# A change to a kernel

A Trainium2 kernel in raw Bass for eight cores. Each change is traced through the code before it is run; then its result is given, and at the end why.

## The inputs

From the reference program:

~~~python
kernel_name = 'mk_macaron_d2_jaxref_1024_58c4aa'
~~~

The reference program's inputs, by name, type and shape, before any split over the cores:

~~~text
L0_attn_x: float32 [8, 2048, 1024]
L0_attn_Wq: float32 [1024, 1024]
L0_attn_Wk: float32 [1024, 1024]
L0_attn_Wv: float32 [1024, 1024]
L0_attn_Wo: float32 [1024, 1024]
L0_ffn_cn_w1: float32 [1024, 1024]
L0_ffn_cn_b1: float32 [1024]
L0_ffn_cn_w2: float32 [1024, 512]
L0_ffn_cn_b2: float32 [512]
L0_ffn_cn_w3: float32 [512, 256]
L0_ffn_cn_b3: float32 [256]
L0_ffn_cn_w4: float32 [256, 1]
L0_ffn_cn_b4: float32 [1]
L0_ffn_gc_w1: float32 [1024, 512]
L0_ffn_gc_b1: float32 [512]
L0_ffn_gc_w2: float32 [512, 256]
L0_ffn_gc_b2: float32 [256]
L0_ffn_gc_w3: float32 [256, 1]
L0_ffn_gc_b3: float32 [1]
L0_ffn_adaptive_range: float32 [1]
L1_attn_wq: float32 [1024, 1024]
L1_attn_bq: float32 [1024]
L1_attn_wk: float32 [1024, 1024]
L1_attn_bk: float32 [1024]
L1_attn_wv: float32 [1024, 1024]
L1_attn_bv: float32 [1024]
L1_attn_wo: float32 [1024, 1024]
L1_attn_bo: float32 [1024]
L1_ffn_W_fc: float32 [4096, 1024]
L1_ffn_ln_w: float32 [4096]
L1_ffn_ln_b: float32 [4096]
L1_ffn_W_proj: float32 [1024, 4096]
~~~

## The kernel

This version passes the check below. Parts that the changes do not touch are left out, as marked.

~~~python
import math
import numpy as np
import ml_dtypes
import concourse.bass as bass
import concourse.mybir as mybir
from concourse.alu_op_type import AluOpType as ALU
from concourse.bass_utils import run_bass_kernel_spmd
F32 = mybir.dt.float32
BF16 = mybir.dt.bfloat16
FP8 = mybir.dt.float8e4
AF = mybir.ActivationFunctionType
AX = mybir.AxisListType
NCORES = 8
SEQ = 2048
D = 1024
NCH = 8
HEADS = 16
HD = 64
GRP = 512
NGRP = 4
# ... lines 21 to 95 left out
class Sig:
    def __init__(self, nc, name, counts):
        self.sem = nc.alloc_semaphore(name)
# ... lines 99 to 102 left out
    def up(self, *key):
        self.n += 1
        self.new[key] = self.n
        return self.sem, 1
    def dma(self, *key):
        self.n += 16
        self.new[key] = self.n
        return self.sem, 16
    def at(self, *key):
        return 1 if self.old is None else self.old[key]
def own(inst, sig):
    inst._wait_ge(sig.sem, sig.n)
    return inst
# ... lines 116 to 119 left out
class Kern:
    def __init__(self, counts):
        nc = bass.Bass("TRN2", target_bir_lowering=False)
        self.nc = nc
        self.T, self.V, self.S, self.G, self.Q = nc.tensor, nc.vector, nc.scalar, nc.gpsimd, nc.sync
# ... lines 125 to 128 left out
        names = ["rg", "a1c", "a1cs0", "a1cs1", "a1xs0", "a1xs1", "a1xs2", "a1xs3", "a1xl0", "a1xl1", "a1xl2", "a1xl3", "a1x",
                 "a1wo", "a1rw", "a1pj", "a1sq", "a1ro", "a1rt", "a1nb", "a1nba", "a1sc", "a1exp", "a1msk", "a1pv",
                 "a1ln", "a1rr", "a1cp", "a1ov", "lx_b", "lx_sq", "lx_st", "lx_row", "lx_var", "lx_inv", "lx_n",
                 "f0w_cn1", "f0w_cn2", "f0w_cn3", "f0w_gc1t", "f0w_gc2t", "f0wrep", "f0xl0", "f0xl1", "f0xl2", "f0xl3",
                 "f0fl0", "f0fl1", "f0fl2", "f0fl3", "f0st0", "f0st1", "f0st2", "f0st3", "f0gx", "f0gmm", "f0gt", "f0gf",
                 "f0uv", "f0u", "f0v", "f0h1", "f0h2mm", "f0h2", "f0h3mm", "f0h3", "f0zmm", "f0th", "f0row", "f0r", "f0b",
# ... lines 135 to 141 stand in the diff
            self.sigs[n] = Sig(nc, n, counts)
# ... lines 143 to 147 left out
    def declare_io(self):
# ... lines 149 to 152 left out
        T("xT", [D, SEQ])
        d["y"] = nc.dram_tensor("y", [D, SEQ], F32, kind="ExternalOutput")
# ... lines 155 to 163 left out
        d["xs_a"] = nc.dram_tensor("xs_a", [D, SEQ], F32, kind="Internal")
        d["xs_b"] = nc.dram_tensor("xs_b", [D, SEQ], F32, kind="Internal")
        d["lnxs"] = nc.dram_tensor("lnxs", [D, SEQ], BF16, kind="Internal")
        d["wfcq_d"] = nc.dram_tensor("wfcq_d", [D, 4096], FP8, kind="Internal")
        d["wprq_d"] = nc.dram_tensor("wprq_d", [4096, D], FP8, kind="Internal")
        for k, v in make_consts().items():
            d[k] = nc.inline_tensor(v, k)
    def alloc(self):
        nc = self.nc
        self.off = (int(nc.sbuf_base) + 31) // 32 * 32
        self.sb = {}
        so = {}
        def at(name, shape, dtype, off=None):
            nbytes = int(np.prod(shape[1:])) * {BF16: 2, FP8: 1, F32: 4}[dtype]
            if off is None:
                off = self.off
                self.off = off + ((nbytes + 31) // 32) * 32
            self.sb[name] = nc.alloc_sbuf_tensor_at(name, list(shape), dtype, offset=off).ap()
            so[name] = off
# ... lines 183 to 213 left out
        r1 = self.off
        K = 1024
# ... lines 216 to 219 left out
        at("f0xb", [128, NCH, GRP], BF16, off=r1 + 88 * K)
        at("f0xsq", [128, NCH, GRP], BF16, off=r1 + 56 * K)
        at("cn1", [128, NCH, D], BF16, off=r1 + 96 * K)
        at("cn1n", [128, 4, D], BF16, off=r1 + 112 * K)
        at("cn2", [128, NCH, 512], BF16, off=r1 + 120 * K)
        at("cn3", [128, 4, 256], BF16, off=r1 + 128 * K)
        for i in range(2):
            at(f"f0pre{i}", [128, 2, GRP], BF16, off=r1 + (130 + 2 * i) * K)
            at(f"f0h1b{i}", [128, NCH, GRP], BF16, off=r1 + (150 + 8 * i) * K)
            at(f"f0h2b{i}", [128, 4, GRP], BF16, off=r1 + (166 + 4 * i) * K)
# ... lines 230 to 235 stand in the diff
        at("gc1t", [128, NCH, 512], BF16, off=r1 + 174 * K)
# ... lines 237 to 246 left out
        at("f0gh2", [128, 2], BF16, off=o + 1216)
# ... lines 248 to 255 stand in the diff
        at("a0wk", [128, NCH, D], BF16, off=r1 + 112 * K)
        at("a0P", [128, 16, GRP], BF16, off=r1 + 96 * K)
# ... lines 258 to 266 stand in the diff
        at("gacc", [128, 64], F32, off=r1 + 168 * K)
# ... lines 268 to 270 left out
        at("a0xb", [128, NCH, GRP], BF16, off=r1 + 176 * K)
        at("a0xsq", [128, NCH, GRP], BF16, off=r1 + 184 * K)
# ... lines 273 to 294 stand in the diff
        for i in range(2):
# ... lines 296 to 298 left out
        at("a1xn", [128, NCH, GRP], BF16, off=r1 + 152 * K)
# ... lines 300 to 307 stand in the diff
        at("a1qsq1", [128, GRP], BF16, off=r1 + 150 * K)
# ... lines 309 to 317 left out
    def sp_init(self):
        s, Q, sb, d = self.s, self.Q, self.sb, self.d
        for src, t in CONSTS:
            Q.dma_start(sb[t], d[src].ap()).then_inc(*s["cld"].dma(t))
        Q.dma_start(sb["bvst"], d["l1bv"].ap()).then_inc(*s["cld"].dma("all"))
        Q.wait_ge(s["bvcast"].sem, s["bvcast"].at())
    def dve_init(self):
        s, V, sb = self.s, self.V, self.sb
# ... lines 326 to 328 left out
        bv = sb["srow"].bitcast(BF16)[0:1, 0:D]
# ... lines 330 to 333 left out
    def pe_init(self):
        s, T, sb = self.s, self.T, self.sb
        T.wait_ge(s["bvcast"].sem, s["bvcast"].at())
        T.wait_ge(s["cld"].sem, s["cld"].at("all"))
        bv = sb["srow"].bitcast(BF16)[0:1, 0:D]
        for ng in range(2):
            T.matmul(self.pbig[:, ng * 512:(ng + 1) * 512], sb["ones_row"], bv[:, ng * 512:(ng + 1) * 512],
# ... lines 341 to 347 stand in the diff
        if call == "a":
# ... lines 349 to 352 left out
        gs = sb["gsc"]
        V.tensor_scalar(sb["f0s"][:, 0:1], gs[:, 0:1], 0.5, None, ALU.mult).then_inc(*s["f0wrep"].up(call, 4))
        V.tensor_scalar(sb["f0s"][:, 1:2], gs[:, 1:2], 0.5, None, ALU.mult).then_inc(*s["f0wrep"].up(call, 5))
        V.tensor_scalar(sb["f0s"][:, 2:3], gs[:, 2:3], 0.3, None, ALU.mult).then_inc(*s["f0wrep"].up(call, 6))
        V.tensor_scalar(sb["f0s"][:, 3:4], gs[:, 2:3], -0.7, 0.1, ALU.mult, ALU.add).then_inc(*s["f0wrep"].up(call, 7))
        V.wait_ge(s["f0w_cn1"].sem, s["f0w_cn1"].at(call))
# ... lines 359 to 374 stand in the diff
            elif t < 3:
                Q.wait_ge(s["f0pre"].sem, s["f0pre"].at(call, 9, 3))
            else:
                Q.wait_ge(s["f0pre"].sem, s["f0pre"].at(call, 11, 3))
            Q.dma_start(self.sb[f"f0fx{t}"], src[:, :, t * GRP:(t + 1) * GRP]).then_inc(*s[f"f0fl{t}"].dma(call))
        for t in range(NGRP):
            Q.wait_ge(s["f0fin"].sem, s["f0fin"].at(call, t, 3))
            Q.dma_start(dst[:, :, t * GRP:(t + 1) * GRP], self.sb[f"f0fx{t}"]).then_inc(*s[f"f0st{t}"].dma(call))
        for t in range(NGRP):
            Q.wait_ge(s[f"f0st{t}"].sem, s[f"f0st{t}"].at(call))
    def pe_f0_xst(self, call, t):
        s, T, sb = self.s, self.T, self.sb
        T.wait_ge(s["lx_b"].sem, s["lx_b"].at(call, t))
# ... lines 388 to 396 left out
    def pe_f0_uv(self, call, t, m):
        s, T, sb, pbig = self.s, self.T, self.sb, self.pbig
        xn = sb["xn"][:, :, t * GRP:(t + 1) * GRP]
# ... lines 400 to 402 left out
            T.wait_ge(s["lx_n"].sem, s["lx_n"].at(call, t, 3))
            if t == 0:
                T.wait_ge(s["f0w_cn1"].sem, s["f0w_cn1"].at(call))
# ... lines 406 to 423 left out
        s, T, sb = self.s, self.T, self.sb
# ... lines 425 to 442 left out
        s, T, sb = self.s, self.T, self.sb
# ... lines 444 to 458 left out
        s, T, sb = self.s, self.T, self.sb
# ... lines 460 to 470 left out
        s, T, sb = self.s, self.T, self.sb
# ... lines 472 to 522 left out
        s, S, sb = self.s, self.S, self.sb
        S.wait_ge(s["lx_b"].sem, s["lx_b"].at(call, t))
# ... lines 525 to 529 left out
        s, S, sb = self.s, self.S, self.sb
# ... lines 531 to 534 left out
        s, S, sb, pbig = self.s, self.S, self.sb, self.pbig
# ... lines 536 to 542 left out
        s, S, sb = self.s, self.S, self.sb
# ... lines 544 to 546 left out
            S.wait_ge(s["f0pre"].sem, s["f0pre"].at(call, i, m // 2))
# ... lines 548 to 550 left out
        s, S, sb = self.s, self.S, self.sb
# ... lines 552 to 556 left out
        s, S, sb = self.s, self.S, self.sb
# ... lines 558 to 561 left out
                S.wait_ge(s["lx_n"].sem, s["lx_n"].at(call, 3, 3))
        S.wait_ge(s["f0h3mm"].sem, s["f0h3mm"].at(call, i, m))
        S.activation(sb["f0h3b"][:, m, :], self.f0_bank(i, "h3", m), AF.Gelu, bias=sb["bias_cn3"][:, m:m + 1]).then_inc(*s["f0h3"].up(call, i, m))
    def act_f0_th(self, call, i):
        s, S, sb = self.s, self.S, self.sb
# ... lines 567 to 572 left out
        dst = sb["f0be"][:, t, :] if cyc == 0 else sb["tmpa"]
        S.activation(dst, self.pb[7], AF.Tanh, bias=sb["f0s"][:, 0:1], scale=0.5).then_inc(*s["f0th"].up(call, i))
    def act_f0_gc(self, call, k):
        s, S, sb = self.s, self.S, self.sb
# ... lines 577 to 642 left out
    def dve_f0_cast(self, call, t):
        s, V, sb = self.s, self.V, self.sb
        V.wait_ge(s[f"f0xl{t}"].sem, s[f"f0xl{t}"].at(call))
# ... lines 646 to 652 stand in the diff
        if t:
            V.wait_ge(s["lx_n"].sem, s["lx_n"].at(call, t - 1, 3))
        V.tensor_scalar(sb["tmpb"], self.pb[6], 1.0 / D, None, ALU.mult).then_inc(*s["lx_row"].up(call, t, "mu"))
        own(V.tensor_tensor(sb["tmpa"], sb["tmpb"], sb["tmpb"], ALU.mult), s["lx_row"]).then_inc(*s["lx_row"].up(call, t, "sq"))
# ... lines 657 to 663 stand in the diff
        m22 = sb["m2b"].unsqueeze(1).to_broadcast([128, 2, GRP])
        for k in range(4):
            V.tensor_tensor(xn[:, 2 * k:2 * k + 2, :], xt[:, 2 * k:2 * k + 2, :], inv2, ALU.mult).then_inc(*s["lx_n"].up(call, t, "x", k))
        V.wait_ge(s["lx_n"].sem, s["lx_n"].n)
        for k in range(4):
            V.tensor_tensor(xn[:, 2 * k:2 * k + 2, :], xn[:, 2 * k:2 * k + 2, :], m22, ALU.subtract).then_inc(*s["lx_n"].up(call, t, k))
        own(V.reduce_sum(sb["f0gp"][:, t, :], xn, AX.X), s["lx_n"]).then_inc(*s["f0gx"].up(call, t))
    def dve_f0_u(self, call, t, m):
        s, V, sb = self.s, self.V, self.sb
# ... lines 673 to 675 left out
        s, V, sb = self.s, self.V, self.sb
# ... lines 677 to 682 left out
        s, V, sb = self.s, self.V, self.sb
# ... lines 684 to 690 left out
        s, V, sb = self.s, self.V, self.sb
# ... lines 692 to 698 left out
        V.wait_ge(s["f0pre"].sem, s["f0pre"].n)
# ... lines 700 to 715 left out
        s, V, sb = self.s, self.V, self.sb
# ... lines 717 to 720 left out
            V.wait_ge(s["f0pre"].sem, s["f0pre"].n)
# ... lines 722 to 728 left out
        s, V, sb = self.s, self.V, self.sb
# ... lines 730 to 739 left out
            own(V.tensor_tensor(pre, pre, U[:, ks, :], ALU.add), b).then_inc(*s["f0pre"].up(call, i, k))
        else:
            if k:
                V.wait_ge(s["f0pre"].sem, s["f0pre"].n)
            V.tensor_tensor(tmp, U[:, ks, :], a2, ALU.mult).then_inc(*b.up(call, i, k, 1))
            own(V.tensor_tensor(pre, pre, tmp, ALU.add), b).then_inc(*s["f0pre"].up(call, i, k))
    def dve_f0_final(self, call, t):
        s, V, sb = self.s, self.V, self.sb
        xn, x, f = sb["xn"][:, :, t * GRP:(t + 1) * GRP], sb[f"f0fx{t}"], s["f0y"]
        V.wait_ge(s["f0row"].sem, s["f0row"].at(call, 8 + t))
        V.wait_ge(s["f0pre"].sem, s["f0pre"].n)
# ... lines 751 to 767 left out
    def dve_ffn0(self, call):
        s, V = self.s, self.V
# ... lines 770 to 808 left out
        self.dve_f0_final(call, 2)
# ... lines 810 to 826 stand in the diff
                Q.wait_ge(s["qout"].sem, s["qout"].at(n - 5))
            k = self.q_slot(n)
            Q.dma_start(sb[f"qst{k}"], self.q_src(n)).then_inc(*s[f"qld{k}"].dma(n))
# ... lines 830 to 833 left out
    def q_src(self, n):
        w, c, m0 = self.q_piece(n)
        return self.d[("wfcT", "wprT")[w]].rearrange("(c p) m -> p c m", p=128)[:, c, m0:m0 + 1024]
# ... lines 837 to 839 left out
    def pool_a0_weights(self, names):
        s, G, sb, d = self.s, self.G, self.sb, self.d
        for w in names:
            G.dma_start(sb["a0w" + w], d["l0w" + w].rearrange("(c p) m -> p c m", p=128)).then_inc(*s["a0w" + w].dma())
    def pool_a0_early(self):
# ... lines 845 to 853 stand in the diff
        for t in range(NGRP):
            if t == 0:
                G.wait_ge(s["a0gev"].sem, s["a0gev"].at("v", 15))
            else:
                G.wait_ge(s["a0st"].sem, s["a0st"].at(t - 1))
            G.dma_start(sb["a0xr"], src[:, :, t * GRP:(t + 1) * GRP]).then_inc(*s["a0xr"].dma(t))
# ... lines 860 to 876 stand in the diff
        s, T, sb = self.s, self.T, self.sb
        T.wait_ge(s["lx_b"].sem, s["lx_b"].at(t))
        if t:
            T.wait_ge(s["lx_var"].sem, s["lx_var"].at(t - 1))
        for c in range(NCH):
            T.matmul(self.pb[6], sb["ones_sq"], sb["a0xb"][:, c, :], start=(c == 0), stop=(c == 7))
# ... lines 883 to 896 left out
        s, T, sb = self.s, self.T, self.sb
# ... lines 898 to 908 left out
        s, T, sb = self.s, self.T, self.sb
        T.wait_ge(s["lx_n"].sem, s["lx_n"].at(t, 3))
# ... lines 911 to 918 left out
        s, T, sb = self.s, self.T, self.sb
# ... lines 920 to 929 left out
        s, T, sb = self.s, self.T, self.sb
# ... lines 931 to 940 left out
        s, T, sb = self.s, self.T, self.sb
# ... lines 942 to 954 left out
        s, T, sb = self.s, self.T, self.sb
# ... lines 956 to 978 left out
        s, T, sb = self.s, self.T, self.sb
# ... lines 980 to 1003 left out
        s, S, sb = self.s, self.S, self.sb
        S.wait_ge(s["lx_b"].sem, s["lx_b"].at(t))
# ... lines 1006 to 1010 left out
        s, S, sb = self.s, self.S, self.sb
# ... lines 1012 to 1015 left out
        s, S = self.s, self.S
        n = self.a0n["S"]
        self.a0n["S"] += 1
        S.wait_ge(s["a0mm"].sem, s["a0mm"].at(*key))
        S.activation(dst, self.a0_ring(n), AF.Copy).then_inc(*s["a0gev"].up(*key))
    def act_a0_absload(self, n):
        s, S = self.s, self.S
        S.dma_start(self.sb[f"qst{n % 3}"], self.q_src(n)).then_inc(*s[f"qla{n % 3}"].dma(n))
    def act_a0_abs(self):
        s, S, sb = self.s, self.S, self.sb
# ... lines 1026 to 1030 left out
            S.wait_ge(s["qabs"].sem, s["qabs"].at(n - 1))
# ... lines 1032 to 1038 left out
        s, S, sb = self.s, self.S, self.sb
# ... lines 1040 to 1054 left out
        sb = self.sb
# ... lines 1056 to 1061 left out
        s, S, sb = self.s, self.S, self.sb
# ... lines 1063 to 1067 left out
        s, S, sb = self.s, self.S, self.sb
# ... lines 1069 to 1074 left out
    def act_a0(self):
        s, S, sb = self.s, self.S, self.sb
# ... lines 1077 to 1080 left out
        self.act_a0_xsq(2)
        self.act_a0_xinv(2)
# ... lines 1083 to 1093 stand in the diff
                self.act_a0_abs()
# ... lines 1095 to 1100 stand in the diff
            if t + 1 < NGRP:
                self.act_a0_q(t + 1)
                self.act_a0_v(t + 1)
# ... lines 1104 to 1114 stand in the diff
        if t:
            V.wait_ge(s["lx_n"].sem, s["lx_n"].at(t - 1, 3))
        V.tensor_scalar(sb["tmpb"], self.pb[6], 1.0 / D, None, ALU.mult).then_inc(*s["lx_row"].up(t, "mu"))
        own(V.tensor_tensor(sb["tmpa"], sb["tmpb"], sb["tmpb"], ALU.mult), s["lx_row"]).then_inc(*s["lx_row"].up(t, "sq"))
# ... lines 1119 to 1125 stand in the diff
        m22 = sb["m2b"].unsqueeze(1).to_broadcast([128, 2, GRP])
        for k in range(4):
            V.tensor_tensor(xn[:, 2 * k:2 * k + 2, :], xt[:, 2 * k:2 * k + 2, :], inv2, ALU.mult).then_inc(*s["lx_n"].up(t, "x", k))
        V.wait_ge(s["lx_n"].sem, s["lx_n"].n)
        for k in range(4):
            V.tensor_tensor(xn[:, 2 * k:2 * k + 2, :], xn[:, 2 * k:2 * k + 2, :], m22, ALU.subtract).then_inc(*s["lx_n"].up(t, k))
    def dve_a0_norm(self, t):
        s, V, sb = self.s, self.V, self.sb
# ... lines 1134 to 1137 left out
    def dve_a0_mask(self, t):
        s, V, sb = self.s, self.V, self.sb
        for j in range(4):
# ... lines 1141 to 1143 left out
            if kc == 0:
                V.wait_ge(s["a0tri"].sem, s["a0tri"].at())
            V.tensor_tensor(blk, blk, sb["tri"], ALU.mult).then_inc(*s["a0msk"].up(t, j))
    def dve_a0_out(self, t):
        s, V, sb = self.s, self.V, self.sb
# ... lines 1149 to 1153 left out
        for m in range(NCH):
            V.wait_ge(s["a0pv"].sem, s["a0pv"].at(t, m))
# ... lines 1156 to 1158 left out
            if m == 0:
                V.wait_ge(s["a0xr"].sem, s["a0xr"].at(t))
            own(V.tensor_tensor(sb["a0xr"][:, m, :], sb["a0xr"][:, m, :], sb["tmpb"], ALU.add), s["a0ov"]).then_inc(*s["a0res"].up(t, m))
# ... lines 1162 to 1165 left out
    def dve_quant(self, count):
        s, V, sb = self.s, self.V, self.sb
        for n in range(self.a0n["V"], self.a0n["V"] + count):
            w = self.q_piece(n)[0]
            thr, nthr = sb["scal"][:, 1 + 2 * w:2 + 2 * w], sb["scal"][:, 2 + 2 * w:3 + 2 * w]
# ... lines 1171 to 1180 stand in the diff
        s, V, sb = self.s, self.V, self.sb
        f, q = s["qfin"], sb["qt8"]
        V.wait_ge(s["qabs"].sem, s["qabs"].at(32 * w + 31))
# ... lines 1184 to 1187 left out
        V.tensor_scalar(sb["scal"][:, 1 + 2 * w:2 + 2 * w], q[:, 2 + w:3 + w], 0.5, None, ALU.mult).then_inc(*f.up("thr", w))
        V.tensor_scalar(sb["scal"][:, 2 + 2 * w:3 + 2 * w], q[:, 2 + w:3 + w], -0.5, None, ALU.mult).then_inc(*f.up("neg", w))
        V.wait_ge(f.sem, f.n)
    def dve_a0(self):
        self.dve_a0_cast(0)
        for t in range(NGRP):
# ... lines 1194 to 1216 left out
    def sp_a1(self):
        s, Q, sb, d = self.s, self.Q, self.sb, self.d
# ... lines 1219 to 1235 left out
        for m in range(4):
            Q.wait_ge(s[f"a1xs{m}"].sem, s[f"a1xs{m}"].at(NGRP - 1, m + 4))
    def sp_a1_xload(self, t, m, now=False):
        s, Q = self.s, self.Q
# ... lines 1240 to 1245 left out
        Q.dma_start(self.sb[f"a1xr{m % 4}"], self.d["xs_b"].rearrange("(c p) t -> p c t", p=128)[:, m, t * GRP:(t + 1) * GRP]).then_inc(*s[f"a1xl{m % 4}"].dma(t, m))
    def pool_a1(self):
        s, G, sb, d = self.s, self.G, self.sb, self.d
        def xload(t):
            G.wait_ge(s["a1pj"].sem, s["a1pj"].at(t - 1, "v", 7))
            G.dma_start(sb["a1xn"], d["xs_b"].rearrange("(c p) t -> p c t", p=128)[:, :, t * GRP:(t + 1) * GRP]).then_inc(*s["a1x"].dma(t))
        for m in range(NCH):
            G.dma_start(sb[f"a1wo{m}"], d["l1wo"].rearrange("(c p) m -> p c m", p=128)[:, :, m * 128:(m + 1) * 128]).then_inc(*s["a1wo"].dma(m))
        for t in range(1, NGRP):
            xload(t)
        G.wait_ge(s["a1pj"].sem, s["a1pj"].at(NGRP - 1, "v", 7))
        self.f1_wfc(G, "b")
    def pool_a1_early(self):
# ... lines 1259 to 1265 stand in the diff
        for w in "kv":
            G.dma_start(sb["a1w" + w], d["l1w" + w].rearrange("(c p) m -> p c m", p=128)).then_inc(*s["a0w" + w].dma("a1"))
    def pe_a1_ring(self, sig, *key):
# ... lines 1269 to 1273 left out
        self.a1last["ring", n % 2] = sig, key
        return self.pb[6 + n % 2]
    def pe_a1_pair(self, sig, *key):
# ... lines 1277 to 1289 left out
        s, T, sb = self.s, self.T, self.sb
        w = "q" if b < 8 else "k"
        if b == 0:
            T.wait_ge(s["lx_n"].sem, s["lx_n"].at("a1", t, 3))
# ... lines 1294 to 1300 left out
        s, T, sb = self.s, self.T, self.sb
# ... lines 1302 to 1308 left out
    def pe_a1_step(self, t, k):
        s, T, sb = self.s, self.T, self.sb
        xn = sb["a1xn"]
# ... lines 1312 to 1334 left out
                T.wait_ge(s["a0wv"].sem, s["a0wv"].at("a1"))
# ... lines 1336 to 1345 left out
        s, T, sb = self.s, self.T, self.sb
# ... lines 1347 to 1350 left out
            T.wait_ge(s["a1wo"].sem, s["a1wo"].at(7))
# ... lines 1352 to 1356 left out
        s, T, sb = self.s, self.T, self.sb
# ... lines 1358 to 1368 left out
        s, T, sb = self.s, self.T, self.sb
# ... lines 1370 to 1403 left out
        s, S, sb = self.s, self.S, self.sb
# ... lines 1405 to 1429 left out
    def act_a1_exp(self, i):
        s, S, sb = self.s, self.S, self.sb
# ... lines 1432 to 1436 left out
        src = self.a1_pair(i).rearrange("p (h q) -> p h q", h=2)[:, :, o:GRP]
        S.activation(sb[f"a1P{i % 4}"][:, :, o:GRP], src, AF.Exp, bias=sb["a1neg"][:, t % 2, p:p + 1], scale=0.125).then_inc(*s["a1exp"].up(i))
    def act_a1_ln(self, i):
        s, S, sb = self.s, self.S, self.sb
# ... lines 1441 to 1445 left out
        s, S, sb = self.s, self.S, self.sb
# ... lines 1447 to 1464 left out
    def dve_a1_step(self, t, k):
        s, V, sb = self.s, self.V, self.sb
        xn, x = sb["a1xn"], s["lx_n"]
# ... lines 1468 to 1486 left out
        if 4 <= k < 20:
            b = k - 4
            m = b % 8
            raw, dst = sb[f"a1raw{b % 2}"], self.a1_roped(t, b)
# ... lines 1491 to 1537 left out
        s, V, sb = self.s, self.V, self.sb
# ... lines 1539 to 1544 left out
        s, V, sb = self.s, self.V, self.sb
# ... lines 1546 to 1553 left out
        s, V, sb = self.s, self.V, self.sb
# ... lines 1555 to 1559 left out
        s, V, sb = self.s, self.V, self.sb
# ... lines 1561 to 1563 left out
    def dve_a1(self):
        s, V, sb = self.s, self.V, self.sb
# ... lines 1566 to 1585 left out
        for m in range(NCH):
            self.dve_a1_wo(NGRP - 1, m)
    def sp_ffn1(self, call):
        s, Q, sb, d = self.s, self.Q, self.sb, self.d
        dst = d["xs_b"] if call == "a" else d["y"]
        def load(t):
# ... lines 1592 to 1609 stand in the diff
            ks = slice(k * 1024, (k + 1) * 1024)
            e.dma_start(sb["wfcq"][:, :, ks], d["wfcq_d"].rearrange("(c p) m -> p c m", p=128)[:, :, ks]).then_inc(*s[f"f1wf{k}{call}"].dma())
    def pe_ffn1_cols(self):
        s, T, sb = self.s, self.T, self.sb
        T.wait_ge(s["f1wp"].sem, s["f1wp"].at("a"))
        T.wait_ge(s["cwsplit"].sem, s["cwsplit"].at("all"))
        for m in range(NCH):
            for c in range(32):
                i = T.matmul(self.pb[6][:, m * 4:m * 4 + 4], sb["wprq"][:, c, m * 128:(m + 1) * 128], sb["wcols"][:, c, :],
                             start=(c == 0), stop=(c == 31))
        i.then_inc(*s["cwmm"].up())
    def dve_ffn1_split(self):
        s, V, sb = self.s, self.V, self.sb
        for j, w in ((0, "lnw"), (2, "lnb")):
            V.tensor_copy(sb["wcols"][:, :, j], sb[w]).then_inc(*s["cwsplit"].up(w))
            own(V.tensor_tensor(sb["wcols"][:, :, j + 1], sb[w], sb["wcols"][:, :, j], ALU.subtract), s["cwsplit"]).then_inc(*s["cwsplit"].up(w, 1))
        s["cwsplit"].new[("all",)] = s["cwsplit"].n
    def dve_ffn1_cols(self):
        s, V, sb = self.s, self.V, self.sb
# ... lines 1629 to 1632 left out
        own(V.tensor_tensor(sb["ncw"], sb["ncw"], cols[:, :, 1], ALU.subtract), s["cwev"]).then_inc(*s["cwev"].up(2))
        own(V.scalar_tensor_tensor(sb["hcb"], cols[:, :, 3], 0.5, sb["hcb"], ALU.mult, ALU.add), s["cwev"]).then_inc(*s["cwev"].up(3))
    def pe_ffn1_xstat(self, call, t):
        s, T, sb = self.s, self.T, self.sb
        T.wait_ge(s["lx_b"].sem, s["lx_b"].at("f1" + call, t))
# ... lines 1638 to 1647 left out
        s, T, sb, pbig = self.s, self.T, self.sb, self.pbig
# ... lines 1649 to 1680 left out
                        T.wait_ge(s["f1gs"].sem, s["f1gs"].at(call, t, c // 2))
# ... lines 1682 to 1684 left out
                    T.wait_ge(s["f1accq"].sem, s["f1accq"].at(call, t, 15))
# ... lines 1686 to 1693 left out
        s, S, sb = self.s, self.S, self.sb
        if k == 0:
            S.wait_ge(s["lx_b"].sem, s["lx_b"].at("f1" + call, t))
# ... lines 1697 to 1700 left out
        s, S, sb = self.s, self.S, self.sb
# ... lines 1702 to 1704 left out
    def act_ffn1(self, call):
        s, S, sb, pbig = self.s, self.S, self.sb, self.pbig
# ... lines 1707 to 1710 left out
        def square(t, p):
            if p >= 4:
                S.wait_ge(s["f1accq"].sem, s["f1accq"].at(call, t, p - 4))
            elif t:
                S.wait_ge(s["f1accq"].sem, s["f1accq"].at(call, t - 1, 12 + p))
            S.wait_ge(s["f1g"].sem, s["f1g"].at(call, t, 2 * p + 1))
            S.activation(sb[f"gsq{p % 4}"], sb[f"g{p % 4}"], AF.Square).then_inc(*s["f1q"].up(call, t, p))
        for t in range(NGRP):
            for p in range(16):
                if p >= 4:
                    S.wait_ge(s["f1accs"].sem, s["f1accs"].at(call, t, p - 4))
                    S.wait_ge(s["f1q"].sem, s["f1q"].at(call, t, p - 4))
                elif t:
                    S.wait_ge(s["f1accs"].sem, s["f1accs"].at(call, t - 1, 12 + p))
                    S.wait_ge(s["f1q"].sem, s["f1q"].at(call, t - 1, 12 + p))
# ... lines 1726 to 1731 left out
                if t + 1 < NGRP and p >= 12:
                    self.act_ffn1_xsq(call, t + 1, p - 12)
            square(t, 15)
            if t + 1 < NGRP:
                self.act_ffn1_xinv(call, t + 1)
            S.wait_ge(s["f1hvar"].sem, s["f1hvar"].at(call, t))
            S.activation(sb["hinv"], sb["hinv"], AF.Ln, bias=sb["scal"][:, 0:1]).then_inc(*s["f1xact"].up(call, t, "h"))
# ... lines 1739 to 1749 stand in the diff
        if t:
            V.wait_ge(s["f1ln"].sem, s["f1ln"].at(call, t - 1, 3))
        V.tensor_scalar(sb["tmpb"], self.pb[4], 1.0 / D, None, ALU.mult).then_inc(*s["lx_row"].up("f1" + call, t, "mu"))
        own(V.tensor_tensor(sb["tmpa"], sb["tmpb"], sb["tmpb"], ALU.mult), s["lx_row"]).then_inc(*s["lx_row"].up("f1" + call, t, "sq"))
        own(V.scalar_tensor_tensor(sb["tmpa"], self.pb[5], 1.0 / D, sb["tmpa"], ALU.mult, ALU.subtract), s["lx_row"]).then_inc(*s["lx_var"].up("f1" + call, t))
    def dve_ffn1_lnx(self, call, t):
        s, V, sb = self.s, self.V, self.sb
        lnx, xb = sb[f"lnx{t % 2}"], sb["xb"]
        V.wait_ge(s["lx_inv"].sem, s["lx_inv"].at("f1" + call, t))
        V.tensor_tensor(sb["m2b"], sb["tmpb"], sb["invb"], ALU.mult).then_inc(*s["lx_row"].up("f1" + call, t, "m2"))
        if t >= 2:
            V.wait_ge(s["f1fc"].sem, s["f1fc"].at(call, t - 2, 31))
        V.wait_ge(s["lx_row"].sem, s["lx_row"].at("f1" + call, t, "m2"))
        for k in range(4):
            for c in (2 * k, 2 * k + 1):
                i = V.tensor_tensor(lnx[:, c, :], xb[:, c, :], sb["invb"], ALU.mult)
            i.then_inc(*s["lx_row"].up("f1" + call, t, "x", k))
        V.wait_ge(s["lx_row"].sem, s["lx_row"].n)
        for k in range(4):
            for c in (2 * k, 2 * k + 1):
                i = V.tensor_tensor(lnx[:, c, :], lnx[:, c, :], sb["m2b"], ALU.subtract)
            i.then_inc(*s["f1ln"].up(call, t, k))
    def dve_ffn1(self, call):
        s, V, sb, pbig = self.s, self.V, self.sb, self.pbig
# ... lines 1774 to 1776 left out
            self.dve_ffn1_split()
# ... lines 1778 to 1784 stand in the diff
                if p == 0 and t:
                    V.wait_ge(s["f1pr"].sem, s["f1pr"].at(call, t - 1, 7))
                for j in range(2):
                    i = V.tensor_scalar(sb["gs"][:, 2 * p + j, :], g[:, j, :], sb["lnw"][:, 2 * p + j:2 * p + j + 1], None, ALU.mult)
                i.then_inc(*s["f1gs"].up(call, t, p))
                if p == 0:
                    if t:
                        V.wait_ge(s["f1hst"].sem, s["f1hst"].at(call, t - 1))
                    V.tensor_copy(sb["accs"], g).then_inc(*s["f1accs"].up(call, t, p))
                else:
                    own(V.tensor_tensor(sb["accs"], sb["accs"], g, ALU.add), s["f1accs"]).then_inc(*s["f1accs"].up(call, t, p))
                V.wait_ge(s["f1q"].sem, s["f1q"].at(call, t, p))
                if p == 0:
                    V.tensor_copy(sb["accq"], gq).then_inc(*s["f1accq"].up(call, t, p))
                else:
                    own(V.tensor_tensor(sb["accq"], sb["accq"], gq, ALU.add), s["f1accq"]).then_inc(*s["f1accq"].up(call, t, p))
# ... lines 1801 to 1809 left out
            V.tensor_scalar(sb["hmu"], self.pb[4], 1.0 / 4096.0, None, ALU.mult).then_inc(*s["f1hrow"].up(call, t, "mu"))
            own(V.tensor_tensor(sb["hinv"], sb["hmu"], sb["hmu"], ALU.mult), s["f1hrow"]).then_inc(*s["f1hrow"].up(call, t, "sq"))
            own(V.scalar_tensor_tensor(sb["hinv"], self.pb[5], 1.0 / 4096.0, sb["hinv"], ALU.mult, ALU.subtract),
                s["f1hrow"]).then_inc(*s["f1hvar"].up(call, t))
            for m in range(NCH):
                V.wait_ge(s["f1pr"].sem, s["f1pr"].at(call, t, m))
                i = V.scalar_tensor_tensor(sb["ep1"], sb["hmu"], sb["ncw"][:, m:m + 1], prb[m % 3], ALU.mult, ALU.add)
# ... lines 1817 to 1879 left out
    def pool(self):
        G = self.G
        for ph in self.order:
            if ph == "ffn0a":
                self.pool_ffn0_weights("a")
# ... lines 1885 to 1890 stand in the diff
                self.pool_a1_early()
            elif ph == "attn1":
                self.pool_a1()
            self.fence(G, ph)
# ... lines 1895 to 1928 left out
~~~

## The check

Each version is built for the chip and then run in the instruction-level simulator with its race detector on. The run must end, and the outputs must be finite and agree with the reference within bounds. A version can fail by a data race, a semaphore race, a deadlock, NaN or inf, wrong values, a read of memory that it has not written, or a refusal by the build. The simulator fills memory that was never written with NaN and refuses most reads of bytes that still belong to an earlier tile.

## Change 1, to the kernel above

~~~diff
--- before.py
+++ after.py
@@ -135,7 +135,7 @@
                  "f0pre", "f0y", "f0fin", "phase", "cld", "qfin", "qfinmm", "qlt", "qout", "f1ln", "f1fc", "f1g", "f1q",
                  "f1gs", "f1accs", "f1accq", "f1hst", "f1hrow", "f1hvar", "f1hinv", "f1pr", "f1t1", "f1t2", "f1ep", "cwsplit",
                  "cwmm", "cwev", "f1wf0a", "f1wf1a", "f1wf2a", "f1wf3a", "f1wf0b", "f1wf1b", "f1wf2b", "f1wf3b", "f1wp", "f1xact", "bvcast", "bvmm", "bvev", "qld0",
-                 "qld1", "qld2", "qld3", "qld4", "qla0", "qla1", "qla2", "qst0", "qst1", "qabs", "a0tri", "a0wq", "a0wk", "a0wv", "a0wo", "a0xr", "a0st",
+                 "qld1", "qld2", "qld3", "qld4", "qla0", "qla1", "qla2", "qst0", "qst1", "qst2", "qst3", "qabs", "a0tri", "a0wq", "a0wk", "a0wv", "a0wo", "a0xr", "a0st",
                  "a0mm", "a0gev", "a0qsq", "a0nmm", "a0mx", "a0nba", "a0nb", "a0sc", "a0exp", "a0msk", "a0sum", "a0rec",
                  "a0pv", "a0ov", "a0res", "f1x0", "f1x1", "f1st0", "f1st1", "eps"]
         for n in names:
@@ -230,6 +230,7 @@
         at("gc2t", [128, 4, 256], BF16, off=r1 + 130 * K)
         at("f0xtA", [128, NCH, GRP], F32, off=r1 + 134 * K)
         at("f0xtB", [128, NCH, GRP], F32, off=r1 + 158 * K)
+        at("f0xtC", [128, NCH, GRP], F32, off=r1 + 64 * K)
         for i, o in enumerate((134, 32, 64, 48)):
             at(f"f0fx{i}", [128, NCH, GRP], F32, off=r1 + o * K)
         at("f0al", [128, 4, GRP], F32, off=r1 + 174 * K)
@@ -248,8 +249,8 @@
         at("f0s", [128, 16], F32, off=o + 1248)
         at("f0tmp", [128, 2, GRP], BF16, off=o + 2048)
         at("v_tm", [128, 16, D], BF16, off=r1 + 32 * K)
-        at("a0wv", [128, NCH, D], BF16, off=r1 + 32 * K)
-        at("a0wo", [128, NCH, D], BF16, off=r1 + 48 * K)
+        at("a0wv", [128, NCH, D], BF16, off=r1 + 96 * K)
+        at("a0wo", [128, NCH, D], BF16, off=r1 + 112 * K)
         at("a0G", [128, NCH, D], BF16, off=r1 + 80 * K)
         at("a0Wvo", [128, NCH, D], BF16, off=r1 + 64 * K)
         at("a0wq", [128, NCH, D], BF16, off=r1 + 96 * K)
@@ -258,9 +259,9 @@
         at("a0xr", [128, NCH, GRP], F32, off=r1 + 112 * K)
         for i in range(2):
             at(f"a0qp{i}", [128, NCH, GRP], BF16, off=r1 + (128 + 8 * i) * K)
-            at(f"a0xt{i}", [128, NCH, GRP], F32, off=r1 + (144 + 16 * i) * K)
             at(f"qlt{i}", [128, 1024], BF16, off=r1 + (160 + 2 * i) * K)
             at(f"qout{i}", [128, 1024], FP8, off=r1 + (164 + i) * K)
+            at(f"qout{2 + i}", [128, 1024], FP8, off=r1 + (174 + i) * K)
         for i, o in enumerate((144, 148, 152, 156, 170)):
             at(f"qst{i}", [128, 1024], F32, off=r1 + o * K)
         at("a0junk", [128, 1024], BF16, off=r1 + 166 * K)
@@ -273,22 +274,22 @@
         at("a0qs", [128, NCH, GRP], BF16, off=r1 + 184 * K)
         for i in range(2):
             at(f"lnx{i}", [128, NCH, GRP], BF16, off=r1 + 8 * i * K)
-            at(f"xt{i}", [128, NCH, GRP], F32, off=r1 + (120 + 16 * i) * K)
-        at("xb", [128, NCH, GRP], BF16, off=r1 + 16 * K)
-        at("wprq", [128, 32, D], FP8, off=r1 + 24 * K)
-        at("gs", [128, 32, GRP], BF16, off=r1 + 56 * K)
+            at(f"xt{i}", [128, NCH, GRP], F32, off=r1 + (134 - 16 * i) * K)
+        at("wprq", [128, 32, D], FP8, off=r1 + 16 * K)
+        at("gs", [128, 32, GRP], BF16, off=r1 + 48 * K)
         at("wcols", [128, 32, 4], BF16, off=so["a1tri"])
-        at("wfcq", [128, NCH, 4096], FP8, off=r1 + 88 * K)
+        at("wfcq", [128, NCH, 4096], FP8, off=r1 + 80 * K)
         for i in range(4):
-            at(f"g{i}", [128, 2, GRP], BF16, off=r1 + (152 + 2 * i) * K)
-            at(f"gsq{i}", [128, 2, GRP], BF16, off=r1 + (160 + 2 * i) * K)
-        at("accs", [128, 2, GRP], F32, off=r1 + 168 * K)
-        at("accq", [128, 2, GRP], F32, off=r1 + 172 * K)
-        for i, n in enumerate(("hmu", "hinv", "ep1", "ep2")):
-            at(n, [128, GRP], F32, off=r1 + (176 + 2 * i) * K)
-        at("xsq", [128, NCH, GRP], BF16, off=r1 + 184 * K)
+            at(f"g{i}", [128, 2, GRP], BF16, off=r1 + (150 + 2 * i) * K)
+            at(f"gsq{i}", [128, 2, GRP], BF16, off=r1 + (158 + 2 * i) * K)
+        at("accs", [128, 2, GRP], F32, off=r1 + 166 * K)
+        at("accq", [128, 2, GRP], F32, off=r1 + 170 * K)
+        for n, o in (("hmu", 112), ("hinv", 114), ("ep1", 116), ("ep2", 190)):
+            at(n, [128, GRP], F32, off=r1 + o * K)
+        at("xb", [128, NCH, GRP], BF16, off=r1 + 174 * K)
+        at("xsq", [128, NCH, GRP], BF16, off=r1 + 182 * K)
         at("bvst", [1, D], F32, off=r1)
-        for w, o in (("q", 0), ("k", 88), ("v", 104)):
+        for w, o in (("q", 0), ("k", 80), ("v", 96)):
             at("a1w" + w, [128, NCH, D], BF16, off=r1 + o * K)
         at("a1k", [128, NCH, SEQ], BF16, off=r1 + 16 * K)
         at("a1v", [128, 16, D], BF16, off=r1 + 48 * K)
@@ -300,8 +301,8 @@
         for i in range(4):
             at(f"a1xr{i}", [128, GRP], F32, off=r1 + (160 + 2 * i) * K)
             at(f"a1P{i}", [128, 2, GRP], BF16, off=r1 + (174 + 2 * i) * K)
-        for i, o in enumerate((80, 82, 84, 86, 120, 122, 124, 126)):
-            at(f"a1wo{i}", [128, NCH, 128], BF16, off=r1 + o * K)
+        for i in range(NCH):
+            at(f"a1wo{i}", [128, NCH, 128], BF16, off=r1 + (112 + 2 * i) * K)
         at("a1pvc", [128, GRP], F32, off=r1 + 188 * K)
         at("a1t2", [128, GRP], BF16, off=r1 + 190 * K)
         at("a1qsq0", [128, GRP], BF16, off=r1 + 191 * K)
@@ -341,7 +342,7 @@
                      start=True, stop=True).then_inc(*s["bvmm"].up(ng))
     def pool_ffn0_weights(self, call):
         s, G, sb, d = self.s, self.G, self.sb, self.d
-        for w, t in (("cn_w1", "cn1"), ("cn_w2", "cn2"), ("cn_w3", "cn3"), ("gc_w1", "gc1t"), ("gc_w2", "gc2t")):
+        for w, t in (("cn_w1", "cn1"),) * (call == "a") + (("cn_w2", "cn2"), ("cn_w3", "cn3"), ("gc_w1", "gc1t"), ("gc_w2", "gc2t")):
             G.dma_start(sb[t], d[w].rearrange("(c p) m -> p c m", p=128)).then_inc(*s["f0w_" + t].dma(call))
     def dve_ffn0_weights(self, call):
         s, V, sb = self.s, self.V, self.sb
@@ -359,16 +360,20 @@
         V.tensor_scalar(sb["cn1n"], sb["cn1"][:, 2:6, :], -1.0, None, ALU.mult).then_inc(*s["f0wrep"].up(call, "neg"))
     def f0_src(self, call):
         return self.d["xT"] if call == "a" else self.d["xs_b"]
-    def f0_xt(self, t):
+    def f0_xt(self, call, t):
+        if t == 0 and call == "b":
+            return self.sb["f0xtC"]
         return self.sb["f0xtB" if t == 1 else "f0xtA"]
     def sp_ffn0(self, call):
         s, Q, d = self.s, self.Q, self.d
         src = self.f0_src(call).rearrange("(c p) t -> p c t", p=128)
         dst = d["xs_a"].rearrange("(c p) t -> p c t", p=128)
         for t in range(NGRP):
-            if t >= 2:
+            if call == "b" and t == 0:
+                continue
+            if t == 3 or t == 2 and call == "a":
                 Q.wait_ge(s["lx_n"].sem, s["lx_n"].at(call, 0 if t == 2 else 2, "x", 3))
-            Q.dma_start(self.f0_xt(t), src[:, :, t * GRP:(t + 1) * GRP]).then_inc(*s[f"f0xl{t}"].dma(call))
+            Q.dma_start(self.f0_xt(call, t), src[:, :, t * GRP:(t + 1) * GRP]).then_inc(*s[f"f0xl{t}"].dma(call))
         for t in range(NGRP):
             if t == 0:
                 Q.wait_ge(s["lx_n"].sem, s["lx_n"].at(call, 3, "x", 3))
@@ -646,7 +651,7 @@
         if t:
             V.wait_ge(s["lx_st"].sem, s["lx_st"].at(call, t - 1))
             V.wait_ge(s["lx_sq"].sem, s["lx_sq"].at(call, t - 1, 3))
-        V.tensor_copy(sb["f0xb"], self.f0_xt(t)).then_inc(*s["lx_b"].up(call, t))
+        V.tensor_copy(sb["f0xb"], self.f0_xt(call, t)).then_inc(*s["lx_b"].up(call, t))
     def dve_f0_rows_ln(self, call, t):
         s, V, sb = self.s, self.V, self.sb
         V.wait_ge(s["lx_st"].sem, s["lx_st"].at(call, t))
@@ -657,7 +662,7 @@
         own(V.scalar_tensor_tensor(sb["tmpa"], self.pb[7], 1.0 / D, sb["tmpa"], ALU.mult, ALU.subtract), s["lx_row"]).then_inc(*s["lx_var"].up(call, t))
     def dve_f0_xn(self, call, t):
         s, V, sb = self.s, self.V, self.sb
-        xn, xt = sb["xn"][:, :, t * GRP:(t + 1) * GRP], self.f0_xt(t)
+        xn, xt = sb["xn"][:, :, t * GRP:(t + 1) * GRP], self.f0_xt(call, t)
         V.wait_ge(s["lx_inv"].sem, s["lx_inv"].at(call, t))
         V.tensor_tensor(sb["m2b"], sb["tmpb"], sb["invb"], ALU.mult).then_inc(*s["lx_n"].up(call, t, "m2"))
         inv2 = sb["invb"].unsqueeze(1).to_broadcast([128, 2, GRP])
@@ -810,17 +815,14 @@
         self.dve_f0_final(call, 3)
     def sp_a0(self):
         s, Q, sb, d = self.s, self.Q, self.sb, self.d
-        src = d["xs_a"].rearrange("(c p) t -> p c t", p=128)
-        for t in range(NGRP):
-            if t >= 2:
-                Q.wait_ge(s["lx_n"].sem, s["lx_n"].at(t - 2, "x", 3))
-            Q.dma_start(sb[f"a0xt{t % 2}"], src[:, :, t * GRP:(t + 1) * GRP]).then_inc(*s[f"f0xl{t}"].dma())
-        Q.wait_ge(s["lx_n"].sem, s["lx_n"].at(2, "x", 3))
-        Q.wait_ge(s["lx_n"].sem, s["lx_n"].at(3, "x", 3))
         Q.dma_start(sb["tri"], d["tri"].ap()).then_inc(*s["a0tri"].dma())
         for n in range(64, 128):
             if n == 96:
                 Q.wait_ge(s["qabs"].sem, s["qabs"].at(63))
+            if n == 112:
+                Q.wait_ge(s["a0mm"].sem, s["a0mm"].at("vt", 3, 7))
+                Q.wait_ge(s["a0st"].sem, s["a0st"].at(0))
+                Q.dma_start(sb["f0xtC"], d["xs_b"].rearrange("(c p) t -> p c t", p=128)[:, :, 0:GRP]).then_inc(*s["f0xl0"].dma("b"))
             if 66 <= n < 96:
                 Q.wait_ge(s["qout"].sem, s["qout"].at(n - 2))
             elif n >= 99:
@@ -845,9 +847,10 @@
         s, G = self.s, self.G
         G.wait_ge(s["f0h2mm"].sem, s["f0h2mm"].at("a", 11, 3))
         self.pool_a0_weights("qk")
+        G.wait_ge(s["a0mm"].sem, s["a0mm"].at("g", 15))
+        self.pool_a0_weights("vo")
     def pool_a0(self):
         s, G, sb, d = self.s, self.G, self.sb, self.d
-        self.pool_a0_weights("vo")
         src = d["xs_a"].rearrange("(c p) t -> p c t", p=128)
         dst = d["xs_b"].rearrange("(c p) t -> p c t", p=128)
         n = 64
@@ -860,17 +863,20 @@
             for k in range(self.q_share(t)):
                 w, c, m0 = self.q_piece(n)
                 G.wait_ge(s["qout"].sem, s["qout"].at(n))
-                G.dma_start(d[("wfcq_d", "wprq_d")[w]].rearrange("(c p) m -> p c m", p=128)[:, c, m0:m0 + 1024], sb[f"qout{n % 2}"]).then_inc(*s[f"qst{n % 2}"].dma(n))
+                G.dma_start(d[("wfcq_d", "wprq_d")[w]].rearrange("(c p) m -> p c m", p=128)[:, c, m0:m0 + 1024], sb[f"qout{n % 4}"]).then_inc(*s[f"qst{n % 4}"].dma(n))
                 n += 1
+            if t == 3:
+                G.wait_ge(s["a0pv"].sem, s["a0pv"].at(3, 7))
+                G.dma_start(sb["cn1"], d["cn_w1"].rearrange("(c p) m -> p c m", p=128)).then_inc(*s["f0w_cn1"].dma("b"))
             G.wait_ge(s["a0res"].sem, s["a0res"].at(t, 7))
             G.dma_start(dst[:, :, t * GRP:(t + 1) * GRP], sb["a0xr"]).then_inc(*s["a0st"].dma(t))
         for n in range(n, 128):
             w, c, m0 = self.q_piece(n)
             G.wait_ge(s["qout"].sem, s["qout"].at(n))
-            G.dma_start(d[("wfcq_d", "wprq_d")[w]].rearrange("(c p) m -> p c m", p=128)[:, c, m0:m0 + 1024], sb[f"qout{n % 2}"]).then_inc(*s[f"qst{n % 2}"].dma(n))
+            G.dma_start(d[("wfcq_d", "wprq_d")[w]].rearrange("(c p) m -> p c m", p=128)[:, c, m0:m0 + 1024], sb[f"qout{n % 4}"]).then_inc(*s[f"qst{n % 4}"].dma(n))
         G.wait_ge(s["a0st"].sem, s["a0st"].at(3))
-        for n in (126, 127):
-            G.wait_ge(s[f"qst{n % 2}"].sem, s[f"qst{n % 2}"].at(n))
+        for n in range(124, 128):
+            G.wait_ge(s[f"qst{n % 4}"].sem, s[f"qst{n % 4}"].at(n))
     def q_share(self, t):
         return (13, 13, 20, 17)[t]
     def pe_a0_xst(self, t):
@@ -1083,11 +1089,10 @@
         self.act_a0_xsq(3)
         self.act_a0_q(0)
         self.act_a0_xinv(3)
+        S.wait_ge(s["lx_n"].sem, s["lx_n"].at(2, "x", 3))
         for i in range(16):
             self.act_a0_ring(sb["a0Wvo"][:, i // 2, (i % 2) * 512:(i % 2) * 512 + 512], "v", i)
             if i == 1:
-                S.wait_ge(s["lx_n"].sem, s["lx_n"].at(2, "x", 3))
-                S.wait_ge(s["lx_n"].sem, s["lx_n"].at(3, "x", 3))
                 for n in range(3):
                     self.act_a0_absload(n)
             elif i >= 2:
@@ -1095,6 +1100,7 @@
                 if i < 4:
                     self.act_a0_abs()
         self.act_a0_norm(0)
+        S.wait_ge(s["lx_n"].sem, s["lx_n"].at(3, "x", 3))
         self.act_a0_v(0)
         for t in range(NGRP):
             self.act_a0_exp(t)
@@ -1104,11 +1110,10 @@
                 self.act_a0_norm(t + 1)
     def dve_a0_cast(self, t):
         s, V, sb = self.s, self.V, self.sb
-        V.wait_ge(s[f"f0xl{t}"].sem, s[f"f0xl{t}"].at())
         if t:
             V.wait_ge(s["lx_st"].sem, s["lx_st"].at(t - 1))
             V.wait_ge(s["lx_sq"].sem, s["lx_sq"].at(t - 1, 3))
-        V.tensor_copy(sb["a0xb"], sb[f"a0xt{t % 2}"]).then_inc(*s["lx_b"].up(t))
+        V.tensor_copy(sb["a0xb"], sb[f"f0fx{t}"]).then_inc(*s["lx_b"].up(t))
     def dve_a0_ln(self, t):
         s, V, sb = self.s, self.V, self.sb
         V.wait_ge(s["lx_st"].sem, s["lx_st"].at(t))
@@ -1119,7 +1124,7 @@
         own(V.scalar_tensor_tensor(sb["tmpa"], self.pb[7], 1.0 / D, sb["tmpa"], ALU.mult, ALU.subtract), s["lx_row"]).then_inc(*s["lx_var"].up(t))
         if t + 1 < NGRP:
             self.dve_a0_cast(t + 1)
-        xn, xt = sb["xn"][:, :, t * GRP:(t + 1) * GRP], sb[f"a0xt{t % 2}"]
+        xn, xt = sb["xn"][:, :, t * GRP:(t + 1) * GRP], sb[f"f0fx{t}"]
         V.wait_ge(s["lx_inv"].sem, s["lx_inv"].at(t))
         V.tensor_tensor(sb["m2b"], sb["tmpb"], sb["invb"], ALU.mult).then_inc(*s["lx_n"].up(t, "m2"))
         inv2 = sb["invb"].unsqueeze(1).to_broadcast([128, 2, GRP])
@@ -1171,10 +1176,11 @@
             k = self.q_slot(n)
             V.wait_ge(s[f"qld{k}"].sem, s[f"qld{k}"].at(n))
             if n >= 66:
-                V.wait_ge(s[f"qst{n % 2}"].sem, s[f"qst{n % 2}"].at(n - 2))
                 V.wait_ge(s["qout"].sem, s["qout"].at(n - 2))
+            if n >= 68:
+                V.wait_ge(s[f"qst{n % 4}"].sem, s[f"qst{n % 4}"].at(n - 4))
             V.tensor_scalar(sb[f"qlt{n % 2}"], sb[f"qst{k}"], nthr, None, ALU.is_lt).then_inc(*s["qlt"].up(n))
-            own(V.scalar_tensor_tensor(sb[f"qout{n % 2}"], sb[f"qst{k}"], thr, sb[f"qlt{n % 2}"], ALU.is_gt, ALU.subtract, saturate=False),
+            own(V.scalar_tensor_tensor(sb[f"qout{n % 4}"], sb[f"qst{k}"], thr, sb[f"qlt{n % 2}"], ALU.is_gt, ALU.subtract, saturate=False),
                 s["qlt"]).then_inc(*s["qout"].up(n))
         self.a0n["V"] += count
     def dve_a0_qfin(self, w):
@@ -1259,7 +1265,7 @@
         s, G, sb, d = self.s, self.G, self.sb, self.d
         G.wait_ge(s["f1fc"].sem, s["f1fc"].at("a", 3, 31))
         G.dma_start(sb["a1wq"], d["l1wq"].rearrange("(c p) m -> p c m", p=128)).then_inc(*s["a0wq"].dma("a1"))
-        for sig in ("f1gs", "f1accs", "f1q"):
+        for sig in ("f1gs", "f1accs", "f1accq"):
             G.wait_ge(s[sig].sem, s[sig].at("a", 3, 15))
         G.wait_ge(s["f1st0"].sem, s["f1st0"].at("a", 0))
         G.dma_start(sb["a1xn"], d["xs_b"].rearrange("(c p) t -> p c t", p=128)[:, :, 0:GRP]).then_inc(*s["a1x"].dma(0))
@@ -1592,18 +1598,19 @@
             if t >= 2:
                 Q.wait_ge(s[f"f1st{t % 2}"].sem, s[f"f1st{t % 2}"].at(call, t - 2))
             Q.dma_start(sb[f"xt{t % 2}"], d["xs_a"].rearrange("(c p) t -> p c t", p=128)[:, :, t * GRP:(t + 1) * GRP]).then_inc(*s[f"f1x{t % 2}"].dma(call, t))
-        load(0)
-        if call == "a":
-            self.f1_wfc(Q, call)
+        if call == "b":
+            load(0)
         Q.dma_start(sb["wprq"], d["wprq_d"].rearrange("(c p) m -> p c m", p=128)).then_inc(*s["f1wp"].dma(call))
         load(1)
         for t in range(NGRP):
             Q.wait_ge(s["f1ep"].sem, s["f1ep"].at(call, t, NCH - 1))
-            Q.dma_start(dst.rearrange("(c p) t -> p c t", p=128)[:, :, t * GRP:(t + 1) * GRP], sb[f"xt{t % 2}"]).then_inc(*s[f"f1st{t % 2}"].dma(call, t))
+            Q.dma_start(dst.rearrange("(c p) t -> p c t", p=128)[:, :, t * GRP:(t + 1) * GRP], self.f1_xt(call, t)).then_inc(*s[f"f1st{t % 2}"].dma(call, t))
             if t + 2 < NGRP:
                 load(t + 2)
         for t in (NGRP - 2, NGRP - 1):
             Q.wait_ge(s[f"f1st{t % 2}"].sem, s[f"f1st{t % 2}"].at(call, t))
+    def f1_xt(self, call, t):
+        return self.sb["f0fx0" if call == "a" and t == 0 else f"xt{t % 2}"]
     def f1_wfc(self, e, call):
         s, sb, d = self.s, self.sb, self.d
         for k in range(4):
@@ -1739,11 +1746,12 @@
             own(S.activation(sb["hinv"], sb["hinv"], AF.Exp, scale=-0.5, bias=sb["scal"][:, 6:7]), s["f1xact"]).then_inc(*s["f1hinv"].up(call, t))
     def dve_ffn1_cast(self, call, t):
         s, V, sb = self.s, self.V, self.sb
-        V.wait_ge(s[f"f1x{t % 2}"].sem, s[f"f1x{t % 2}"].at(call, t))
+        if t or call == "b":
+            V.wait_ge(s[f"f1x{t % 2}"].sem, s[f"f1x{t % 2}"].at(call, t))
         if t:
             V.wait_ge(s["lx_st"].sem, s["lx_st"].at("f1" + call, t - 1))
             V.wait_ge(s["f1ln"].sem, s["f1ln"].at(call, t - 1, 3))
-        V.tensor_copy(sb["xb"], sb[f"xt{t % 2}"]).then_inc(*s["lx_b"].up("f1" + call, t))
+        V.tensor_copy(sb["xb"], self.f1_xt(call, t)).then_inc(*s["lx_b"].up("f1" + call, t))
     def dve_ffn1_xrows(self, call, t):
         s, V, sb = self.s, self.V, self.sb
         V.wait_ge(s["lx_st"].sem, s["lx_st"].at("f1" + call, t))
@@ -1778,7 +1786,7 @@
         self.dve_ffn1_xrows(call, 0)
         self.dve_ffn1_lnx(call, 0)
         for t in range(NGRP):
-            xt = sb[f"xt{t % 2}"]
+            xt = self.f1_xt(call, t)
             for p in range(16):
                 g, gq = sb[f"g{p % 4}"], sb[f"gsq{p % 4}"]
                 V.wait_ge(s["f1g"].sem, s["f1g"].at(call, t, 2 * p + 1))
@@ -1885,6 +1893,8 @@
                 self.pool_a0_early()
             elif ph == "ffn0b":
                 self.pool_ffn0_weights("b")
+                G.wait_ge(self.s["f0pre"].sem, self.s["f0pre"].at("b", 11, 3))
+                self.f1_wfc(G, "a")
             elif ph == "attn0":
                 self.pool_a0()
             elif ph == "ffn1a":
~~~

### Trace

1. Diff, hunk by hunk.
 - Names: semaphores `qst2`, `qst3`.
 - alloc: `f0xtC` at 64K. `a0wv`/`a0wo` go from 32/48K to 96/112K. `a0xt0/1` are removed. `qout2/3` sit at 174/175K. The ffn1 and a1 buffers are repacked.
 - ffn0: the `cn1` DMA for call "b" moves to `pool_a0`, and the t=0 load for "b" moves to `sp_a0`.
 - attn0: reads `f0fx{t}` in place of reloading. "vo" loads move into `pool_a0_early`. The quant output ring grows from 2 to 4.
 - ACT: the `lx_n` waits move.
 - ffn1: t=0 of "a" reads `f0fx0`, and `f1_wfc` for "a" is issued by Pool in ffn0b.
 - `pool_a1_early`: waits `f1accq` in place of `f1q`.

2. New ffn1 map in KiB:
 - lnx 0-16, wprq 16-48, gs 48-80 (32*512*2 = 32K), wfcq 80-112;
 - hmu 112, hinv 114, ep1 116, xt1 118-134, xt0 134-150;
 - g 150-158, gsq 158-166, accs 166-170, accq 170-174, xb 174-182, xsq 182-190, ep2 190-192.
 No two overlap, and the end stays at 192K. `f0fx0` is at 134K, the same bytes as `xt0`, so an unprinted use of `xt0` would still hit the right bytes.

3. Do the f0fx tiles survive into attn0 until DVE has read them? They are f0fx0 134-150, f1 32-48, f2 64-80, f3 48-64.
 - `a0Wvo` (64-80) is written by the "v" ring, now after `S.wait_ge(... at(2, "x", 3))`. The multiplies of t=2 are the last readers of f0fx2.
 - `v_tm` (32-64) is written by `act_a0_v(0)`, now after `at(3, "x", 3)`. That count also covers t=1.
 - `a0qp0` (128-136) overlaps f0fx0 at 134-136. Its producer is fed by a PE step whose printed wait is `lx_n ... at(t, 3)`, which is later than the t=0 multiplies. That covers it, given that this wait belongs to the q product.
 - `qst0/1` (144-152) overlap f0fx0. The ACT absloads come after the t=2 wait, and SP reuses these slots only from n=96, behind `qabs(63)`.

4. SP lost its two `lx_n` waits before n=64. Where do pieces 64 and 65 land? `q_slot` is not shown. ACT uses slots n%3 = 0..2 until `qabs(63)`, which leaves slots 3 and 4 (156-160 and 170-174). Neither touches any f0fx tile, and the removed a0xt tiles were what those waits protected.

5. The removed `f0xl{t}` wait in `dve_a0_cast`. f0fx is written in place by DVE, and SP waits every `f0st{t}` at the end of `sp_ffn0`. The fence body is left out. Cross-phase reuse all over the kernel rests on it, and it sits between this write and this read.

6. Does `pool_a0_early` deadlock? It runs in the branch before `self.fence(G, ph)` of ffn0a and now waits `a0mm ("g", 15)`. If PE made "g" only after that fence, Pool would never arrive.
 The ACT ring index is `self.a0n["S"]`, so ACT evacuates this ring, and "g" needs ACT drains before product 15. In `act_a0`, four lines are hidden before `act_a0_xsq(2)`, which is just the room for xsq/xinv of t=0 and t=1. `act_a0_q(0)`, which needs a0G, follows with no "g" ring in the printed lines. "g" is therefore drained in the ffn0a tail, where wq/wk are already loaded after `f0h2mm ("a", 11, 3)`. No cycle follows from this, though the PE lines are hidden and this remains an inference.

7. The "vo" loads overwrite wq (96-112) and wk (112-128) after "g" 15. The Trainium skill's TensorE page says matmuls complete in program order, so all 16 products have read their operands. Later, `a0P` (96-112) is written by exp, which stands after the "v" ring on ACT. `a0xr` (112-128) waits `a0gev ("v", 15)`. Both come after the last read of wv and wo.

8. Could ACT waiting for `lx_n(2,"x",3)` before "v" 0 stall DVE? `dve_a0_ln(2)` needs `lx_inv(2)` and the cast of t=3, and ACT issued `xsq(2)`, `xinv(2)` earlier. The old code waited even for t=3 at i=1. DVE needs nothing from the "v" ring to reach that count.

9. Quant ring by numbers.
 - n=64..67 write qout0..3 without a store wait.
 - n=68 waits `qst0` at 64; n=127 waits `qst3` at 123.
 - qlt stays two deep: `qout(n-2)` is still waited.
 - Each qst semaphore has one store in flight, because store n follows quant n, which waited store n-4. No wait can be met by a different store.
 - The last waits cover 124..127, so both quantized DRAM tensors are complete.
 - qout2/3 lie at 174-176, above qst4 (170-174) and below a0xb (176).

10. Early `f0xtC` load at n=112. It waits `a0mm ("vt", 3, 7)`, the last reader of a0Wvo, and `a0st(0)`, so the xs_b group 0 has landed. Can SP block what it waits for? v(3) is made in iteration t=2, and Pool's shares reach 64+13+13+20-1 = 109 by then. Pieces up to 111 are loaded ahead of the stop, so a DVE schedule on the same shares is not starved. The key `("b",)` on `f0xl0` matches `at(call)` in `dve_f0_cast`.

11. ffn0b loads: t=1 uses B, t=2 uses A at once since t=0 is in C, and t=3 waits `lx_n(b,2,"x",3)` for A. Call "a" keeps both waits. Products that could refill 64-80 wait `lx_n(call, t, 3)`, after f0xtC is read.

12. Early cn1 (96-112) over a0P. It waits `a0pv(3,7)`, with PE in order; the row sums are on hidden lines, but the division by them precedes output. Pool issues it after its stores through 126, before `a0res`, and PE needs nothing later from Pool. `f0w_cn1 ("b")` is incremented once.

13. `f1_wfc(G, "a")` in ffn0b writes 80-112 after `f0pre(b,11,3)`. f0xb (88-96) and cn1 (96-112) serve the statistics and u/v products that precede the last combination. The 80-88 tenant is hidden, but a0G at 80-96 is filled in the ffn0a tail by step 6. wfcq_d was completed by Pool's own waits in attn0.

14. ffn1a t=0: no load, the cast skips `f1x0`, and t=2's load waits `f1st0(a,0)`, the store out of f0fx0. Call "b" still loads t=0.

15. `a1xn` (152-160) now covers g1..g3 and gsq0. `f1accq(3,15)` implies `f1q(3,15)` and the gsq reads, while `f1gs` and `f1accs` close the DVE reads of g. a1wk/a1wv at 80-112 follow `f1fc(a,3,31)`. a1wo at 112-128 is loaded in attn1 after the fence, and `f1_wfc` for "b" covers only a1wk/a1wv after "v" 7.

16. Weighing: no certain fault appears. The riskiest new access is the "vo" load with its wait in ffn0a. It is closed by `a0mm ("g", 15)` for the bytes and, for the hang, by the inferred place of the "g" ring. The forecast is a pass, with deadlock the main residual.

Verdict before the run: it passes the check (chance of passing: 77 in 100).

### Result

The version passed the check. It also gave the right result on a Trainium2 chip.

## Why change 1 passed

A near version read memory that it had not written, or went out of bounds:

~~~text
RuntimeError: Attempt to read data for sbuf tensor xt0_152 (id: 115) accessed memory that's potentially conflicting with
  - f0fx0_103 (line 181, 
~~~

From that version to this one:

~~~diff
--- before.py
+++ after.py
@@ -1605,9 +1605,11 @@
         for t in range(NGRP):
             Q.wait_ge(s["f1ep"].sem, s["f1ep"].at(call, t, NCH - 1))
-            Q.dma_start(dst.rearrange("(c p) t -> p c t", p=128)[:, :, t * GRP:(t + 1) * GRP], sb[f"xt{t % 2}"]).then_inc(*s[f"f1st{t % 2}"].dma(call, t))
+            Q.dma_start(dst.rearrange("(c p) t -> p c t", p=128)[:, :, t * GRP:(t + 1) * GRP], self.f1_xt(call, t)).then_inc(*s[f"f1st{t % 2}"].dma(call, t))
             if t + 2 < NGRP:
                 load(t + 2)
         for t in (NGRP - 2, NGRP - 1):
             Q.wait_ge(s[f"f1st{t % 2}"].sem, s[f"f1st{t % 2}"].at(call, t))
+    def f1_xt(self, call, t):
+        return self.sb["f0fx0" if call == "a" and t == 0 else f"xt{t % 2}"]
     def f1_wfc(self, e, call):
         s, sb, d = self.s, self.sb, self.d
@@ -1750,5 +1752,5 @@
             V.wait_ge(s["lx_st"].sem, s["lx_st"].at("f1" + call, t - 1))
             V.wait_ge(s["f1ln"].sem, s["f1ln"].at(call, t - 1, 3))
-        V.tensor_copy(sb["xb"], sb[f"xt{t % 2}"]).then_inc(*s["lx_b"].up("f1" + call, t))
+        V.tensor_copy(sb["xb"], self.f1_xt(call, t)).then_inc(*s["lx_b"].up("f1" + call, t))
     def dve_ffn1_xrows(self, call, t):
         s, V, sb = self.s, self.V, self.sb
@@ -1785,5 +1787,5 @@
         self.dve_ffn1_lnx(call, 0)
         for t in range(NGRP):
-            xt = sb[f"xt{t % 2}"]
+            xt = self.f1_xt(call, t)
             for p in range(16):
                 g, gq = sb[f"g{p % 4}"], sb[f"gsq{p % 4}"]
~~~

The riskiest spot is group 0 of the first ffn1 call. `load(0)` now runs only `if call == "b"`, so in call "a" no DMA fills `xt0` before its first read. The data is what ffn0b left in `f0fx0`, at 134K. `xt0` also starts at 134K (`134 - 16 * i`, i = 0), and both are 16 KiB of F32, 134K to 150K.

Equal bytes are not enough for the check, which refuses most reads of bytes that still belong to an earlier tile. `f1_xt` decides it: for call "a", t = 0 it returns `f0fx0`, and the cast, the local `xt` of `dve_ffn1` (whose uses are on left-out lines) and the store to `dst` all take it. The bytes are then read under the name that wrote them.

The near version lacked `f1_xt` and read `sb[f"xt{t % 2}"]` in those three places. Its message names `xt0_152` as conflicting with `f0fx0_103`. The first such read is likely the cast, though the message names no instruction. The rule comes from the check's description and this message.

The first printed write under `xt0` in call "a" is the load of t = 2, after `f1st0` at ("a", 0), which counts the store out of `f0fx0`. What the near version would do on a chip is not run.

The trace in hindsight. The forecast was right, but the naming rule that makes this change delicate was missed. Step 14 decided that spot: no load, a skipped `f1x0`, and t = 2 held by `f1st0(a,0)`. It did not ask under which name the cast, the `xt` of `dve_ffn1` and the store read.

Step 2 is right that an unprinted use of `xt0` "would still hit the right bytes", 134K to 150K, but wrong to take that as a reassurance: the near version's read of `xt0` at those bytes was refused.

Step 6 guessed the place of the "g" ring; steps 4, 5, 12 and 13 leaned on left-out lines (`q_slot`, the fence, the row sums, the tenant of 80K to 88K). The pass settles for this run that Pool's wait does not hang and that no race was reported there.

To carry over. When a change drops a load because an earlier phase's buffer already holds the data at the same address, check that every read before the next write, the store included, uses the name that wrote the bytes, and that the next load there waits for that store.
